# A change to a kernel

A Trainium2 kernel in Tile for eight cores. Each change is traced through the code before it is run; then its result is given, and at the end why.

## The inputs

From the reference program:

~~~python
kernel_name = 'mk_flamingo_gated_d1_seqx_r8_827809'
~~~

The reference program's inputs, by name, type and shape, before any split over the cores:

~~~text
x: bfloat16 [16, 256, 128]
ctx_1024: bfloat16 [16, 1601, 128]
g_xattn: bfloat16 [1]
g_ffn: bfloat16 [1]
L0_xattn_ln_g: bfloat16 [128]
L0_xattn_ln_b: bfloat16 [128]
L0_xattn_cln_g: bfloat16 [128]
L0_xattn_cln_b: bfloat16 [128]
L0_xattn_Wq: bfloat16 [128, 1024]
L0_xattn_Wkv: bfloat16 [128, 128]
L0_xattn_Wo: bfloat16 [1024, 128]
L0_xattn_Wff1: bfloat16 [128, 1024]
L0_xattn_Wff2: bfloat16 [512, 128]
L0_ffn_router_w: bfloat16 [8, 128]
L0_ffn_w1: bfloat16 [8, 128, 512]
L0_ffn_w2: bfloat16 [8, 512, 128]
~~~

## The kernel

This version passes the check below.

~~~python
from collections import deque
import concourse.bass as bass
import concourse.tile as tile
from concourse import mybir
from concourse.masks import make_identity
BF = mybir.dt.bfloat16
F32 = mybir.dt.float32
I32 = mybir.dt.int32
U32 = mybir.dt.uint32
AF = mybir.ActivationFunctionType
OP = mybir.AluOpType
AX = mybir.AxisListType
ET = mybir.EngineType
EPS = 1e-5
def input_shard_spec():
    c = ("core_a", "core_b", "hbm")
    return {"x": (c, None, None), "ctx_1024": (c, None, None)}
def kernel(tc, ins, outs):
    nc = tc.nc
    out = outs[0]
    V, A, G, PE = nc.vector, nc.scalar, nc.gpsimd, nc.tensor
    x, ctx = ins["x"], ins["ctx_1024"]
    with (
        tc.sbuf_pool(name="const", bufs=1) as cp,
        tc.sbuf_pool(name="work", bufs=2) as wp,
        tc.sbuf_pool(name="ptile", bufs=4) as ptp,
        tc.psum_pool(name="ps_s", bufs=2) as ps_s,
        tc.psum_pool(name="ps_o", bufs=2) as ps_o,
        tc.psum_pool(name="ps_m", bufs=2) as ps_m,
        tc.manual_schedule(engines={ET.PE, ET.Activation, ET.DVE, ET.Pool}),
    ):
        xs = cp.tile([128, 2, 2, 128], BF, name="xs")
        cx = cp.tile([128, 2, 12, 128], BF, name="cx")
        cxt = cp.tile([128, 128], BF, name="cxt")
        cxl = cp.tile([2, 128], BF, name="cxl")
        wq = cp.tile([128, 1024], BF, name="wq")
        wkk = cp.tile([128, 128], BF, name="wkk")
        wk2 = cp.tile([128, 128], BF, name="wk2")
        wo = cp.tile([128, 8, 128], BF, name="wo")
        wf1 = cp.tile([128, 1024], BF, name="wf1")
        wf2 = cp.tile([128, 4, 128], BF, name="wf2")
        rw = cp.tile([8, 128], BF, name="rw")
        w1 = cp.tile([128, 8, 512], BF, name="w1")
        w2 = cp.tile([128, 8, 4, 128], BF, name="w2")
        cvec = cp.tile([128, 4], BF, name="cvec")
        ident = cp.tile([128, 128], BF, name="ident")
        gg = cp.tile([128, 2], BF, name="gg")
        def cmain(b):
            return ctx[b, 0:1536, :].rearrange("(p t) d -> p t d", t=12)
        make_identity(nc, ident[:])
        nc.sync.dma_start(out=xs[:, 0], in_=x[0].rearrange("(p j) d -> p j d", j=2))
        nc.sync.dma_start(out=cx[:, 0, 0:4], in_=cmain(0)[:, 0:4])
        for i, n in enumerate(("ln_g", "ln_b", "cln_g", "cln_b")):
            nc.scalar.dma_start(out=cvec[:, i : i + 1], in_=ins["L0_xattn_" + n][:].rearrange("(p o) -> p o", o=1))
        nc.sync.dma_start(out=wkk[:, 0:128], in_=ins["L0_xattn_Wkv"][:, :])
        nc.sync.dma_start(out=wq[:], in_=ins["L0_xattn_Wq"][:, :])
        nc.sync.dma_start(out=cx[:, 0, 4:12], in_=cmain(0)[:, 4:12])
        for b in range(2):
            nc.sync.dma_start(out=cxt[b * 64 : (b + 1) * 64, :], in_=ctx[b, 1536:1600, :])
        nc.sync.dma_start(out=cxl[:], in_=ctx[:, 1600, :])
        nc.sync.dma_start(out=xs[:, 1], in_=x[1].rearrange("(p j) d -> p j d", j=2))
        nc.sync.dma_start(out=cx[:, 1], in_=cmain(1))
        G.dma_start(out=gg[:, 0:1], in_=ins["g_xattn"][:].partition_broadcast(128))
        G.dma_start(out=gg[:, 1:2], in_=ins["g_ffn"][:].partition_broadcast(128))
        nc.sync.dma_start(out=rw[:], in_=ins["L0_ffn_router_w"][:, :])
        nc.sync.dma_start(out=wf1[:], in_=ins["L0_xattn_Wff1"][:, :])
        nc.sync.dma_start(out=wo[:], in_=ins["L0_xattn_Wo"][:, :].rearrange("(c p) d -> p c d", p=128))
        nc.sync.dma_start(out=wf2[:], in_=ins["L0_xattn_Wff2"][:, :].rearrange("(c p) d -> p c d", p=128))
        nc.sync.dma_start(out=w1[:], in_=ins["L0_ffn_w1"][:, :, :].rearrange("e d h -> d e h"))
        for e in range(8):
            nc.sync.dma_start(out=w2[:, e], in_=ins["L0_ffn_w2"][e].rearrange("(c p) d -> p c d", p=128))
        cv32 = cp.tile([128, 4], F32, name="cv32")
        tg = cp.tile([128, 2], F32, name="tg")
        qT = cp.tile([128, 2, 2, 8, 128], BF, name="qT")
        kT = [cp.tile([128, 1536], BF, name=f"kT{b}") for b in range(2)]
        ktt = [cp.tile([128, 64], BF, name=f"ktt{b}") for b in range(2)]
        ktl = [cp.tile([128, 2], BF, name=f"ktl{b}") for b in range(2)]
        va = [cp.tile([128, 12, 65], BF, name=f"va{b}") for b in range(2)]
        vt = [cp.tile([128, 65], BF, name=f"vt{b}") for b in range(2)]
        vl = [cp.tile([128, 65], F32, name=f"vl{b}") for b in range(2)]
        iota = cp.tile([128, 8], F32, name="iota")
        half_neg = cp.tile([128, 1], F32, name="half_neg")
        G.memset(half_neg[:], -0.5)
        for b in range(2):
            G.memset(va[b][:, :, 64:65], 1.0)
            G.memset(vt[b][:, 64:65], 1.0)
            G.memset(vl[b][:, 64:65], 1.0)
            G.memset(ktl[b][:], 0.0)
        for e in range(8):
            G.memset(iota[:, e : e + 1], float(e))
        def ln_stats(srcs, np_=128, eps=EPS, between=None, pool=False, st=None):
            T = len(srcs)
            given = st is not None
            if not given:
                st = wp.tile([128, T, 6], F32, name="ln_st", tag=f"ln_st{T}")
            mv = wp.tile([128, T, 2], F32, name="ln_mv", tag=f"ln_mv{T}", bufs=4)
            rs = wp.tile([128, T], F32, name="ln_rs", tag=f"ln_rs{T}", bufs=4)
            for t, src in enumerate(srcs):
                if not given:
                    V.bn_stats(st[:np_, t], src)
            if between:
                between()
            for t in range(T):
                V.bn_aggr(mv[:np_, t], st[:np_, t])
            vv = wp.tile([128, T], F32, name="ln_vv", tag=f"ln_vv{T}")
            V.tensor_scalar_add(vv[:np_], mv[:np_, :, 1], eps)
            G.tensor_tensor(out=rs[:np_], in0=vv[:np_], in1=half_neg[:np_].to_broadcast([np_, T]), op=OP.pow)
            if not pool:
                return mv, rs
            nm = wp.tile([128, T], F32, name="ln_nm", tag=f"ln_nm{T}")
            V.tensor_scalar(out=nm[:], in0=mv[:, :, 0], scalar1=-1.0, scalar2=None, op0=OP.mult)
            return mv, rs, nm
        def ln_out(z, src, st, t, np_=128):
            mv, rs = st[0], st[1]
            V.tensor_scalar(out=z, in0=src, scalar1=mv[:np_, t, 0:1], scalar2=rs[:np_, t : t + 1], op0=OP.subtract, op1=OP.mult)
        def ln_out_pool(zs, srcs, st, t0):
            mv, rs, nm = st
            for t, (z, src) in enumerate(zip(zs, srcs)):
                G.tensor_scalar(out=z, in0=src, scalar1=nm[:, t0 + t : t0 + t + 1], scalar2=rs[:, t0 + t : t0 + t + 1], op0=OP.add, op1=OP.mult)
        def affine(eng, dst, src, k):
            if eng is A:
                A.activation(out=dst, in_=src, func=AF.Identity, scale=cv32[:, k : k + 1], bias=cv32[:, k + 1 : k + 2])
            else:
                V.tensor_scalar(out=dst, in0=src, scalar1=cv32[:, k : k + 1], scalar2=cv32[:, k + 1 : k + 2], op0=OP.mult, op1=OP.add)
        def copy(eng, dst, src):
            if eng is A:
                A.activation(out=dst, in_=src, func=AF.Copy)
            else:
                V.tensor_copy(dst, src)
        stats = {}
        xnT = cp.tile([128, 2, 2, 128], BF, name="xnT")
        zx = [cp.tile([128, 2, 128], BF, name=f"zx{b}") for b in range(2)]
        zc = [cp.tile([128, 12, 128], BF, name=f"zc{b}") for b in range(2)]
        cnT = [cp.tile([128, 1536], BF, name=f"cnT{b}") for b in range(2)]
        mpool, opool, spool = (ps_m, "m"), (ps_o, "o"), (ps_s, "s")
        def psum(p, shape, dt, name):
            return p[0].tile(shape, dt, name=name, tag=p[1])
        def x_tr(b, j, eng=V):
            pt = ps_m.tile([128, 128], BF, name="pt", tag="m")
            PE.transpose(pt[:], zx[b][:, j], ident[:])
            affine(eng, xnT[:, b, j], pt[:], 0)
        def scaled(eng, dst, src):
            if eng is A:
                A.activation(out=dst, in_=src, func=AF.Copy, scale=0.125)
            else:
                V.tensor_scalar(out=dst, in0=src, scalar1=0.125, scalar2=None, op0=OP.mult)
        def q_proj(b, j, c, engs=(V,), p=mpool):
            n = 4 // len(engs)
            for k, eng in enumerate(engs):
                pq = psum(p, [128, n, 128], F32, "pq")
                for i in range(n):
                    cc = 4 * c + k * n + i
                    PE.matmul(pq[:, i], lhsT=wq[:, cc * 128 : (cc + 1) * 128], rhs=xnT[:, b, j], start=True, stop=True)
                scaled(eng, qT[:, b, j, 4 * c + k * n : 4 * c + (k + 1) * n], pq[:])
        def kv_tr(b, t0, T, eng=V, p=mpool):
            pt = psum(p, [128, 4, 128], BF, "pt4")
            for t in range(T):
                PE.transpose(pt[:, t], zc[b][:, t0 + t], ident[:])
            affine(eng, cnT[b][:, t0 * 128 : (t0 + T) * 128], pt[:, 0:T].rearrange("p j t -> p (j t)"), 2)
        def k_mm(b, t0, T, eng=V, p=mpool):
            pk = psum(p, [128, 512], F32, "pk")
            PE.matmul(pk[:, 0 : T * 128], lhsT=wk2[:], rhs=cnT[b][:, t0 * 128 : (t0 + T) * 128], start=True, stop=True)
            copy(eng, kT[b][:, t0 * 128 : (t0 + T) * 128], pk[:, 0 : T * 128])
        def v_mm(b, t0, T, eng=V, p=mpool):
            pv = psum(p, [128, 4, 64], F32, "pv")
            for t in range(T):
                PE.matmul(pv[:, t], lhsT=cnT[b][:, (t0 + t) * 128 : (t0 + t + 1) * 128], rhs=wkk[:, 64:128], start=True, stop=True)
            copy(eng, va[b][:, t0 : t0 + T, 0:64], pv[:, 0:T])
        zt = cp.tile([128, 128], BF, name="zt")
        zl = cp.tile([2, 128], BF, name="zl")
        cnt = cp.tile([128, 2, 128], BF, name="cnt")
        cnl = cp.tile([128, 2, 128], BF, name="cnl")
        def tail_ln():
            stats["t"] = ln_stats([cxt[:]])
            stats["l"] = ln_stats([cxl[:]], 2)
        def tail_out():
            ln_out(zt[:], cxt[:], stats["t"], 0)
            ln_out(zl[:], cxl[:], stats["l"], 0, 2)
        def tail_tr():
            pt = ps_m.tile([128, 130], BF, name="ptt", tag="m")
            PE.transpose(pt[:, 0:128], zt[:], ident[:])
            PE.transpose(pt[:, 128:130], zl[:], ident[0:2, 0:2])
            for b in range(2):
                affine(V, cnt[:, b, 0:64], pt[:, b * 64 : (b + 1) * 64], 2)
                affine(V, cnl[:, b, 0:1], pt[:, 128 + b : 129 + b], 2)
                G.tensor_copy(cnt[:, b, 64:128], cnt[:, b, 0:64])
                G.tensor_copy(cnl[:, b, 1:128], cnl[:, b, 0:1].to_broadcast([128, 127]))
        def tail_mm(b):
            pk = ps_m.tile([128, 256], F32, name="pkt", tag="m")
            PE.matmul(pk[:, 0:64], lhsT=wk2[:], rhs=cnt[:, b, 0:64], start=True, stop=True)
            PE.matmul(pk[:, 64:65], lhsT=wk2[:], rhs=cnl[:, b, 0:1], start=True, stop=True)
            PE.matmul(pk[:, 128:192], lhsT=cnt[:, b, :], rhs=wkk[:, 64:128], start=True, stop=True)
            PE.matmul(pk[:, 192:256], lhsT=cnl[:, b, :], rhs=wkk[:, 64:128], start=True, stop=True)
            V.tensor_copy(ktt[b][:], pk[:, 0:64])
            V.tensor_copy(ktl[b][0:64, 0:1], pk[0:64, 64:65])
            V.tensor_copy(ktl[b][64:128, 1:2], pk[64:128, 64:65])
            V.tensor_copy(vt[b][:, 0:64], pk[:, 128:192])
            V.tensor_copy(vl[b][:, 0:64], pk[:, 192:256])
        oi = [cp.tile([128, 16, 65], F32, name=f"oi{i}") for i in range(2)]
        base = [cp.tile([128, 16, 65], F32, name=f"base{i}") for i in range(2)]
        on = [cp.tile([128, 16, 64], BF, name=f"on{q}") for q in range(4)]
        plast = [cp.tile([128, 16], F32, name=f"pl{q}") for q in range(4)]
        rec = cp.tile([128, 4, 16, 1], F32, name="rec")
        def qcols(q, c, half):
            return qT[64 * half : 64 * half + 64, q // 2, q % 2, 4 * c : 4 * c + 4, :].rearrange("p h t -> p (h t)")
        def heads(t, c, half):
            return t[:, 8 * c + half : 8 * c + half + 7 : 2]
        def p_last(q):
            ps = ps_m.tile([128, 16], F32, name="psl", tag="m")
            for h in range(8):
                PE.matmul(ps[:, 2 * h : 2 * h + 2], lhsT=qT[:, q // 2, q % 2, h, :], rhs=ktl[q // 2][:], start=True, stop=True)
            src = ps[:]
            if shift["on"]:
                tmp = wp.tile([128, 16], F32, name="pltmp")
                V.tensor_add(tmp[:], ps[:], nmb[q][:])
                src = tmp[:]
            A.activation(out=plast[q][:], in_=src, func=AF.Exp)
            bc = plast[q][:].rearrange("p (h o) -> p h o", o=1).to_broadcast([128, 16, 65])
            G.tensor_mul(base[q % 2][:], bc, vl[q // 2][:].rearrange("p (o d) -> p o d", o=1).to_broadcast([128, 16, 65]))
        def finish_heads(q, c, os_, extra=None):
            tmp = [wp.tile([128, 4, 65], F32, name="otmp", bufs=4) for _ in range(2)]
            for half in range(2):
                V.tensor_add(tmp[half][:], heads(oi[q % 2], c, half), os_[half][:])
            for half in range(2):
                r = heads(rec[:, q], c, half)
                V.reciprocal(r, tmp[half][:, :, 64:65])
                eng = V if q == 3 and c == 1 and half == 0 else G
                eng.tensor_mul(heads(on[q], c, half), tmp[half][:, :, 0:64], r.to_broadcast([128, 4, 64]))
        shift = {"on": False}
        nmb = [cp.tile([128, 16], BF, name=f"nmb{q}") for q in range(4)]
        nrow = cp.tile([1, 4, 16, 128], BF, name="nrow")
        ones = cp.tile([128, 128], BF, name="ones")
        G.memset(ones[:], 1.0)
        def score(dst, lhsT, q, c, half):
            on_ = shift["on"]
            PE.matmul(dst, lhsT=lhsT, rhs=qcols(q, c, half), start=True, stop=not on_)
            if on_:
                n = dst.shape[0]
                PE.matmul(dst.rearrange("p (h t) -> p h t", h=4), lhsT=ones[0:1, 0:n], rhs=heads(nrow[:, q], c, half), start=False, stop=True)
        def row_max(q):
            b, j = q // 2, q % 2
            nm = wp.tile([128, 16], F32, name="nm16")
            for h in range(16):
                r = slice(64 * (h % 2), 64 * (h % 2) + 64)
                lhsT = qT[r, b, j, h // 2, :]
                m2 = wp.tile([128, 2], F32, name="m2")
                s = [ps_s.tile([128, 1024], F32, name="s", tag="s") for _ in range(2)]
                for t in range(3):
                    PE.matmul(s[t // 2][:, (t % 2) * 512 : (t % 2) * 512 + 512], lhsT=lhsT, rhs=kT[b][r, t * 512 : (t + 1) * 512], start=True, stop=True)
                PE.matmul(s[1][:, 512:576], lhsT=lhsT, rhs=ktt[b][r, :], start=True, stop=True)
                PE.matmul(s[1][:, 576:577], lhsT=lhsT, rhs=ktl[b][r, h % 2 : h % 2 + 1], start=True, stop=True)
                V.tensor_reduce(out=m2[:, 0:1], in_=s[0][:], axis=AX.X, op=OP.max)
                V.tensor_reduce(out=m2[:, 1:2], in_=s[1][:, 0:577], axis=AX.X, op=OP.max)
                V.tensor_reduce(out=nm[:, h : h + 1], in_=m2[:], axis=AX.X, op=OP.max)
            V.tensor_scalar(out=nmb[q][:], in0=nm[:], scalar1=-1.0, scalar2=None, op0=OP.mult)
            pt = ps_m.tile([16, 128], BF, name="ptn", tag="m")
            PE.transpose(pt[:], nmb[q][:], ident[:])
            nt = wp.tile([16, 128], BF, name="nt")
            V.tensor_copy(nt[:], pt[:])
            nc.sync.dma_start(out=nrow[:, q].rearrange("o h t -> o (h t)"), in_=nt[:])
        class Tail:
            def __init__(self, q):
                self.q = q
            def qk(self, s):
                kt = ktt[self.q // 2]
                for c in range(2):
                    for half in range(2):
                        score(s[64 * c : 64 * c + 64, half * 512 : (half + 1) * 512], kt[64 * half : 64 * half + 64, :], self.q, c, half)
            def pv(self, p):
                self.part(p, 0)
                return lambda: self.part(p, 1)
            def part(self, p, c):
                q = self.q
                os_ = [ps_m.tile([128, 4, 65], F32, name="om", tag="m") for _ in range(2)]
                r = slice(64 * c, 64 * c + 64)
                for half in range(2):
                    for i in range(4):
                        k = half * 4 + i
                        PE.matmul(os_[half][:, i], lhsT=p[r, k * 128 : (k + 1) * 128], rhs=vt[q // 2][r, :], start=i == 0, stop=True, skip_group_check=True)
                if q == 0 and c == 0:
                    finish_heads(q, c, os_)
                else:
                    for half in range(2):
                        V.tensor_add(heads(oi[q % 2], c, half), heads(base[q % 2], c, half), os_[half][:])
        class Main:
            def __init__(self, q, c, t, os_):
                self.q, self.c, self.t, self.os = q, c, t, os_
            def qk(self, s):
                b = self.q // 2
                for half in range(2):
                    score(s[:, half * 512 : (half + 1) * 512], kT[b][64 * half : 64 * half + 64, self.t * 128 : (self.t + 1) * 128], self.q, self.c, half)
            def pv(self, p):
                q, c, t = self.q, self.c, self.t
                if t == 0:
                    self.os.extend(ps_o.tile([128, 4, 65], F32, name="o", tag="o") for _ in range(2))
                for half in range(2):
                    o = self.os[half]
                    for i in range(4):
                        k = half * 4 + i
                        PE.matmul(o[:, i], lhsT=p[:, k * 128 : (k + 1) * 128], rhs=va[q // 2][:, t], start=t == 0 and i == 0, stop=t == 11, skip_group_check=True)
                if t == 11:
                    if q == 0 and c == 0:
                        for half in range(2):
                            V.tensor_copy(heads(oi[0], c, half), self.os[half][:])
                    else:
                        finish_heads(q, c, self.os)
        def quarter(q):
            steps = []
            for c in range(2):
                os_ = []
                steps += [Main(q, c, t, os_) for t in range(12)]
            steps.insert(20 if q == 0 else 6, Tail(q))
            return steps
        table = {}
        def at(i, fn):
            table.setdefault(i, []).append(fn)
        def run_attention(steps):
            ps = []
            n = len(steps)
            rest = None
            for i in range(n + 2):
                if i < n:
                    s = ps_s.tile([128, 1024], F32, name="s", tag="s")
                    steps[i].qk(s)
                    p = ptp.tile([128, 1024], BF, name="p", tag="p")
                    A.activation(out=p[:], in_=s[:], func=AF.Exp)
                    ps.append(p)
                if rest:
                    rest()
                rest = steps[i - 2].pv(ps[i - 2]) if i >= 2 else None
                for fn in table.pop(i, ()):
                    fn()
            assert not table
        aT = cp.tile([128, 4, 512], BF, name="aT")
        fg = [cp.tile([128, 512], F32, name=f"fg{c}") for c in range(2)]
        fh = [cp.tile([128, 512], F32, name=f"fh{c}") for c in range(2)]
        ft = [cp.tile([128, 512], F32, name=f"ft{c}") for c in range(2)]
        def ff_mm(c):
            ph = ps_m.tile([128, 512], F32, name="ph", tag="m")
            PE.matmul(ph[:], lhsT=wf1[:, c * 128 : (c + 1) * 128], rhs=xnT[:].rearrange("p b j t -> p (b j t)"), start=True, stop=True)
            return ph
        def ff_gate(c):
            ph = ff_mm(4 + c)
            V.tensor_copy(fg[c % 2][:], ph[:])
            A.activation(out=ft[c % 2][:], in_=fg[c % 2][:], func=AF.Tanh, scale=0.5)
        def ff_h(c):
            ph = ff_mm(c)
            V.tensor_mul(fh[c % 2][:], ph[:], fg[c % 2][:])
        def ff_act(c):
            G.tensor_scalar(out=ft[c % 2][:], in0=ft[c % 2][:], scalar1=0.5, scalar2=0.5, op0=OP.mult, op1=OP.add)
            G.tensor_mul(aT[:, c], ft[c % 2][:], fh[c % 2][:])
        x2 = cp.tile([128, 4, 128], F32, name="x2")
        zT = cp.tile([128, 4, 128], BF, name="zT")
        cw = cp.tile([128, 4, 8], F32, name="cw")
        wr = cp.tile([128, 8], BF, name="wr")
        oT = [cp.tile([128, 8, 128], BF, name=f"oT{q}") for q in range(2)]
        z2 = [cp.tile([128, 128], BF, name=f"z2{q}") for q in range(2)]
        def consts2():
            prw = ps_m.tile([128, 8], BF, name="prw", tag="m")
            PE.transpose(prw[:], rw[:], ident[0:8, 0:8])
            V.tensor_copy(wr[:], prw[:])
            A.activation(out=tg[:], in_=gg[:], func=AF.Tanh)
        def o_tr(q, g):
            pt = ps_m.tile([128, 4, 128], BF, name="pto", tag="m")
            for i in range(4):
                c = g * 4 + i
                PE.transpose(pt[:, i], on[q][:, 2 * c : 2 * c + 2, :].rearrange("p h d -> p (h d)"), ident[:])
            V.tensor_copy(oT[q % 2][:, g * 4 : (g + 1) * 4], pt[:])
        def o_proj(q):
            po = ps_m.tile([128, 128], F32, name="po", tag="m")
            for c in range(4):
                PE.matmul(po[:], lhsT=aT[:, c, q * 128 : (q + 1) * 128], rhs=wf2[:, c], start=c == 0, stop=False)
            for c in range(8):
                PE.matmul(po[:], lhsT=oT[q % 2][:, c], rhs=wo[:, c], start=False, stop=c == 7)
            V.scalar_tensor_tensor(out=x2[:, q], in0=po[:], scalar=tg[:, 0:1], in1=xs[:, q // 2, q % 2], op0=OP.mult, op1=OP.add)
        def x2_ln(q):
            stats[q] = ln_stats([x2[:, q]])
        def x2_out(q):
            ln_out(z2[q % 2][:], x2[:, q], stats[q], 0)
        def z_tr(q):
            pt = ps_m.tile([128, 128], BF, name="ptz", tag="m")
            PE.transpose(pt[:], z2[q % 2][:], ident[:])
            V.tensor_copy(zT[:, q], pt[:])
        rt = {}
        def router_a(q):
            pr = ps_m.tile([128, 8], F32, name="pr", tag="m")
            lg = wp.tile([128, 8], F32, name="lg")
            mx = wp.tile([128, 8], F32, name="mx")
            ix = wp.tile([128, 8], U32, name="ix")
            fx = wp.tile([128, 8], F32, name="fx")
            e = wp.tile([128, 8], F32, name="re")
            t = wp.tile([128, 8], F32, name="rt")
            k = wp.tile([128, 8], F32, name="rk")
            sm = wp.tile([128, 4], F32, name="rsm")
            rt[q] = (lg, fx, e, t, k, sm)
            PE.matmul(pr[:], lhsT=zT[:, q], rhs=wr[:], start=True, stop=True)
            V.tensor_copy(lg[:], pr[:])
            V.max(mx[:], lg[:])
            V.max_index(ix[:], mx[:], lg[:])
            V.tensor_copy(fx[:], ix[:])
            V.tensor_scalar(out=lg[:], in0=lg[:], scalar1=mx[:, 0:1], scalar2=None, op0=OP.subtract)
        def router_b(q):
            lg, fx, e, t, k, sm = rt[q]
            A.activation(out=t[:], in_=lg[:], func=AF.Tanh, scale=0.5)
        def router_c(q):
            lg, fx, e, t, k, sm = rt[q]
            V.tensor_scalar(out=e[:], in0=t[:], scalar1=-1.0, scalar2=1.0, op0=OP.mult, op1=OP.add)
            V.reciprocal(e[:], e[:])
            V.scalar_tensor_tensor(out=e[:], in0=t[:], scalar=1.0, in1=e[:], op0=OP.add, op1=OP.mult)
            V.tensor_scalar(out=k[:], in0=iota[:], scalar1=fx[:, 0:1], scalar2=None, op0=OP.is_equal)
            V.scalar_tensor_tensor(out=k[:], in0=iota[:], scalar=fx[:, 1:2], in1=k[:], op0=OP.is_equal, op1=OP.add)
            V.tensor_mul(t[:], k[:], e[:])
            V.tensor_reduce(out=sm[:, 0:1], in_=e[:], axis=AX.X, op=OP.add)
            V.tensor_reduce(out=sm[:, 1:2], in_=t[:], axis=AX.X, op=OP.add)
            V.scalar_tensor_tensor(out=sm[:, 2:3], in0=sm[:, 0:1], scalar=1e-9, in1=sm[:, 1:2], op0=OP.mult, op1=OP.add)
            V.reciprocal(sm[:, 3:4], sm[:, 2:3])
            V.tensor_scalar(out=cw[:, q], in0=t[:], scalar1=sm[:, 3:4], scalar2=tg[:, 1:2], op0=OP.mult, op1=OP.mult)
        mine = cp.tile([128, 4, 128], BF, name="mine")
        def moe_first(qs, e):
            n = len(qs)
            rhs = zT[:, qs[0] : qs[0] + n].rearrange("p q t -> p (q t)")
            g = wp.tile([128, 4, n * 128], BF, name="gl", tag=f"gl{n}", bufs=3)
            per = 1 if n > 2 else 4 // n
            for hh in range(4 // (2 * per)) if per < 4 else range(1):
                s = ps_s.tile([128, 2, 512], F32, name="mh", tag="s")
                for bank in range(2 if per < 4 else 1):
                    for i in range(per):
                        c = (hh * 2 + bank) * per + i
                        PE.matmul(s[:, bank, i * n * 128 : (i + 1) * n * 128], lhsT=w1[:, e, c * 128 : (c + 1) * 128], rhs=rhs, start=True, stop=True)
                if per == 4:
                    A.activation(out=g[:].rearrange("p c t -> p (c t)"), in_=s[:, 0], func=AF.Gelu)
                else:
                    A.activation(out=g[:, hh * 2 * per : (hh + 1) * 2 * per].rearrange("p (k c) t -> p k (c t)", k=2), in_=s[:, :, 0 : per * n * 128], func=AF.Gelu)
            return g
        def moe_second(qs, e, g):
            n = len(qs)
            y = ps_o.tile([128, n, 128], F32, name="my", tag="o")
            for i in range(n):
                for c in range(4):
                    PE.matmul(y[:, i], lhsT=g[:, c, i * 128 : (i + 1) * 128], rhs=w2[:, e, c], start=c == 0, stop=c == 3)
            for i in range(n):
                q = qs[i]
                dst = x2[:, q]
                if e == 7:
                    dst = wp.tile([128, 128], BF, name="mine_v")[:] if shift["on"] else mine[:, q]
                V.scalar_tensor_tensor(out=dst, in0=y[:, i], scalar=cw[:, q, e : e + 1], in1=x2[:, q], op0=OP.mult, op1=OP.add)
                if e == 7 and shift["on"]:
                    G.tensor_copy(mine[:, q], dst)
        every = [cp.tile([128, 8, 2, 128], BF, name=f"every{b}") for b in range(2)]
        def gather(pieces):
            shared = [every[b][:, :, j : j + n] for b, j, n in pieces]
            with tc.collective(replica_groups=[list(range(8))], shared_outs=shared, sems=1) as cc:
                (recv,) = cc.sems
                for (b, j, n), dst in zip(pieces, shared):
                    q = 2 * b + j
                    cc.remote_dma_broadcast_einops(dst.rearrange("p r q d -> p r (q d)"), mine[:, q : q + n].rearrange("p q d -> p (q d)"), remote_sem=recv, repeat="R p f -> S p R f")
                cc.wait_inc(recv, 16 * len(pieces), acquire=shared)
        def store(b):
            dst = out[:, :, :].rearrange("(r b) (p j) d -> b p r (j d)", b=2, j=2)
            nc.sync.dma_start(out=dst[b], in_=every[b][:].rearrange("p r j d -> p r (j d)"))
        def moe(groups, pre={}, post={}):
            pend = deque()
            for k, (qs, e) in enumerate([(qs, e) for qs in groups for e in range(8)]):
                g = moe_first(qs, e)
                if k in pre:
                    pre[k]()
                while len(pend) > (k > 1):
                    moe_second(*pend.popleft())
                pend.append((qs, e, g))
                if k in post:
                    post[k]()
            while pend:
                moe_second(*pend.popleft())
        flag = cp.tile([1, 1], I32, name="flag")
        def check_sums():
            ok = wp.tile([128, 64], F32, name="ok")
            okm = wp.tile([128, 1], BF, name="okm")
            r = rec[:].rearrange("p q h o -> p (q h o)")
            V.tensor_scalar(out=ok[:], in0=r, scalar1=1e30, scalar2=None, op0=OP.is_lt)
            V.scalar_tensor_tensor(out=ok[:], in0=r, scalar=1e-30, in1=ok[:], op0=OP.is_gt, op1=OP.mult)
            V.tensor_reduce(out=okm[:], in_=ok[:], axis=AX.X, op=OP.min)
            return okm
        def sum_flag(okm):
            pf = ps_m.tile([1, 1], F32, name="pf", tag="m")
            PE.matmul(pf[:], lhsT=okm[:], rhs=ones[:, 0:1], start=True, stop=True)
            V.tensor_scalar(out=flag[:], in0=pf[:], scalar1=127.5, scalar2=None, op0=OP.is_lt)
        def base_q0():
            for half in range(2):
                dst = heads(oi[0], 0, half)
                G.tensor_add(dst, dst, heads(base[0], 0, half))
        def attention():
            run_attention(quarter(0) + quarter(1) + quarter(2) + quarter(3))
        post_steps = (lambda q: o_tr(q, 0), lambda q: o_tr(q, 1), o_proj, x2_ln, x2_out, z_tr, router_a, router_b, router_c)
        def again():
            for q in range(4):
                row_max(q)
            shift["on"] = True
            p_last(0)
            p_last(1)
            at(18, base_q0)
            at(36, lambda: p_last(2))
            at(62, lambda: p_last(3))
            attention()
            for q in range(4):
                for fn in post_steps:
                    fn(q)
            moe([[0, 1], [2], [3]])
        EPS2 = EPS * EPS / (1.0 + EPS)
        def ctx_stats(b, t0, T):
            stats[b, t0] = ln_stats([cx[:, b, t0 + t] for t in range(T)], pool=T == 4)
        def ctx_out(b, t0, nv, np_):
            src = [cx[:, b, t0 + t] for t in range(nv + np_)]
            z = [zc[b][:, t0 + t] for t in range(nv + np_)]
            if np_:
                ln_out_pool(z[nv:], src[nv:], stats[b, t0], nv)
            for t in range(nv):
                ln_out(z[t], src[t], stats[b, t0], t)
        warm = cp.tile([128, 512], BF, name="warm")
        V.memset(warm[:], 0.0)
        for _ in range(8):
            pw = ps_s.tile([128, 512], F32, name="pw", tag="s")
            PE.matmul(pw[:], lhsT=warm[:, 0:128], rhs=warm[:], start=True, stop=True)
        def gain_x():
            V.tensor_scalar(out=cv32[:, 0:1], in0=cvec[:, 0:1], scalar1=(1.0 + EPS) ** -0.5, scalar2=None, op0=OP.mult)
            V.tensor_copy(cv32[:, 1:2], cvec[:, 1:2])
        stx = ln_stats([xs[:, 0, 0], xs[:, 0, 1]], eps=EPS2, pool=True)
        ctx_stats(0, 0, 2)
        gain_x()
        ln_out(zx[0][:, 0], xs[:, 0, 0], stx, 0)
        stats[0, 2] = ln_stats([cx[:, 0, 2], cx[:, 0, 3]], between=lambda: ctx_out(0, 0, 2, 0))
        V.tensor_copy(cv32[:, 2:4], cvec[:, 2:4])
        A.activation(out=wk2[:, 0:64], in_=wkk[:, 0:64], func=AF.Copy)
        A.activation(out=wk2[:, 64:128], in_=wkk[:, 0:64], func=AF.Copy)
        x_tr(0, 0, A)
        q_proj(0, 0, 0, (A, A), p=spool)
        kv_tr(0, 0, 2, V, p=opool)
        k_mm(0, 0, 2, A, p=mpool)
        part = {}
        def stats_part(key, srcs, first):
            if first:
                part[key] = wp.tile([128, 4, 6], F32, name="ln_st", tag="ln_st4")
            for t, src in srcs:
                V.bn_stats(part[key][:, t], src)
        stats_part(1, [(t, cx[:, 0, 4 + t]) for t in range(4)], True)
        ctx_out(0, 2, 2, 0)
        stats[0, 4] = ln_stats([None] * 4, pool=True, st=part[1], between=lambda: kv_tr(0, 2, 2, V, p=opool))
        v_mm(0, 0, 2, V)
        def kv_group(b, t0, i, j, k):
            at(i, lambda: kv_tr(b, t0, 4))
            at(j, lambda: k_mm(b, t0, 4))
            at(k, lambda: v_mm(b, t0, 4))
        at(0, lambda: k_mm(0, 2, 2))
        def warm_pe():
            pw = ps_m.tile([128, 512], F32, name="pwm", tag="m")
            PE.matmul(pw[:], lhsT=warm[:, 0:128], rhs=warm[:], start=True, stop=True)
        at(0, lambda: stats_part(2, [(t, cx[:, 0, 8 + t]) for t in range(2)], True))
        at(0, lambda: ctx_out(0, 4, 2, 2))
        at(1, lambda: v_mm(0, 2, 2))
        at(2, lambda: kv_tr(0, 4, 4))
        at(2, lambda: stats_part(2, [(t, cx[:, 0, 8 + t]) for t in range(2, 4)], False))
        at(3, lambda: k_mm(0, 4, 4))
        def g3_stats():
            stats[0, 8] = ln_stats([None] * 4, pool=True, st=part[2])
        at(3, g3_stats)
        at(4, lambda: v_mm(0, 4, 4))
        at(4, lambda: ctx_out(0, 8, 2, 2))
        at(5, lambda: ln_out_pool([zx[0][:, 1]], [xs[:, 0, 1]], stx, 1))
        kv_group(0, 8, 6, 7, 8)
        for i in (1, 2, 4, 5):
            at(i, warm_pe)
        at(9, lambda: q_proj(0, 0, 1))
        at(10, tail_ln)
        at(12, tail_out)
        at(14, tail_tr)
        at(15, lambda: tail_mm(0))
        at(16, lambda: x_tr(0, 1))
        at(17, lambda: p_last(0))
        at(18, base_q0)
        at(18, lambda: q_proj(0, 1, 0))
        at(20, lambda: q_proj(0, 1, 1))
        at(24, lambda: p_last(1))
        at(25, consts2)
        def x1_stats():
            stats["x"] = ln_stats([xs[:, 1, 0], xs[:, 1, 1]], eps=EPS2)
        def x1_out():
            for j in range(2):
                ln_out(zx[1][:, j], xs[:, 1, j], stats["x"], j)
        at(16, x1_stats)
        at(19, x1_out)
        at(28, lambda: [x_tr(1, j) for j in range(2)])
        def ctx_half(b, t0, half):
            stats_part((b, t0), [(t, cx[:, b, t0 + t]) for t in range(2 * half, 2 * half + 2)], half == 0)
        def ctx_end(b, t0):
            stats[b, t0] = ln_stats([None] * 4, pool=True, st=part[b, t0])
        for t0, (h0, h1, end, o, tr, k, v) in ((0, (24, 25, 27, 29, 31, 32, 35)), (4, (29, 30, 31, 33, 36, 37, 38)), (8, (32, 35, 37, 38, 41, 42, 43))):
            at(tr, lambda t0=t0: kv_tr(1, t0, 4))
            at(k, lambda t0=t0: k_mm(1, t0, 4))
            at(v, lambda t0=t0: v_mm(1, t0, 4))
            at(h0, lambda t0=t0: ctx_half(1, t0, 0))
            at(h1, lambda t0=t0: ctx_half(1, t0, 1))
            at(end, lambda t0=t0: ctx_end(1, t0))
            at(o, lambda t0=t0: ctx_out(1, t0, 2, 2))
        at(44, lambda: tail_mm(1))
        for c in range(2):
            at(45 + c, lambda c=c: q_proj(1, 0, c))
            at(61 + 2 * c, lambda c=c: q_proj(1, 1, c))
        at(48, lambda: p_last(2))
        at(74, lambda: p_last(3))
        for c, (a, b, d) in enumerate(((47, 49, 51), (50, 52, 54), (53, 55, 56), (56, 57, 60))):
            at(a, lambda c=c: ff_gate(c))
            at(b, lambda c=c: ff_h(c))
            at(d, lambda c=c: ff_act(c))
        for q, when in ((0, (60, 62, 65, 66, 68, 70, 71, 72, 75)), (1, (66, 67, 69, 70, 73, 76, 77, 78, 81)), (2, (79, 80, 82, 83, 86, 88, 90, 92, 95))):
            for i, fn in zip(when, post_steps):
                at(i, lambda fn=fn, q=q: fn(q))
        attention()
        moe(
            [[0, 1], [2], [3]],
            {},
            {2: lambda: (o_tr(3, 0), o_tr(3, 1)), 3: lambda: (o_proj(3), x2_ln(3), stats.update(ok=check_sums())), 5: lambda: (x2_out(3), sum_flag(stats["ok"])), 6: lambda: z_tr(3), 7: lambda: router_a(3), 9: lambda: (router_b(3), router_c(3))},
        )
        redo = nc.values_load(flag[0:1, 0:1], min_val=0, max_val=1)
        with tc.If(redo > 0):
            again()
        gather([(0, 0, 2)])
        store(0)
        gather([(1, 0, 1)])
        gather([(1, 1, 1)])
        store(1)
~~~

## The check

Each version is built for the chip and then run in the instruction-level simulator with its race detector on. The run must end, and the outputs must be finite and agree with the reference within bounds. A version can fail by a data race, a semaphore race, a deadlock, NaN or inf, wrong values, a read of memory that it has not written, or a refusal by the build. The simulator fills memory that was never written with NaN and refuses most reads of bytes that still belong to an earlier tile. Tile gives a tile its slot at its first write; tiles of one tag take their slots in the order in which the code first writes them, while other ready work may be reordered; a deadlock over slots is found when the kernel is built.

## Change 1, to the kernel above

~~~diff
--- before.py
+++ after.py
@@ -381,8 +381,8 @@
             pt = ps_m.tile([128, 128], BF, name="ptz", tag="m")
             PE.transpose(pt[:], z2[q % 2][:], ident[:])
             V.tensor_copy(zT[:, q], pt[:])
-        rt = {}
-        def router_a(q):
+        router_ops = {}
+        def router_start(q):
             pr = ps_m.tile([128, 8], F32, name="pr", tag="m")
             lg = wp.tile([128, 8], F32, name="lg")
             mx = wp.tile([128, 8], F32, name="mx")
@@ -392,29 +392,36 @@
             t = wp.tile([128, 8], F32, name="rt")
             k = wp.tile([128, 8], F32, name="rk")
             sm = wp.tile([128, 4], F32, name="rsm")
-            rt[q] = (lg, fx, e, t, k, sm)
             PE.matmul(pr[:], lhsT=zT[:, q], rhs=wr[:], start=True, stop=True)
             V.tensor_copy(lg[:], pr[:])
-            V.max(mx[:], lg[:])
-            V.max_index(ix[:], mx[:], lg[:])
-            V.tensor_copy(fx[:], ix[:])
-            V.tensor_scalar(out=lg[:], in0=lg[:], scalar1=mx[:, 0:1], scalar2=None, op0=OP.subtract)
+            router_ops[q] = deque((
+                lambda: V.max(mx[:], lg[:]),
+                lambda: V.max_index(ix[:], mx[:], lg[:]),
+                lambda: V.tensor_copy(fx[:], ix[:]),
+                lambda: V.tensor_scalar(out=lg[:], in0=lg[:], scalar1=mx[:, 0:1], scalar2=None, op0=OP.subtract),
+                lambda: A.activation(out=t[:], in_=lg[:], func=AF.Tanh, scale=0.5),
+                lambda: V.tensor_scalar(out=e[:], in0=t[:], scalar1=-1.0, scalar2=1.0, op0=OP.mult, op1=OP.add),
+                lambda: V.tensor_scalar(out=k[:], in0=iota[:], scalar1=fx[:, 0:1], scalar2=None, op0=OP.is_equal),
+                lambda: V.reciprocal(e[:], e[:]),
+                lambda: V.scalar_tensor_tensor(out=k[:], in0=iota[:], scalar=fx[:, 1:2], in1=k[:], op0=OP.is_equal, op1=OP.add),
+                lambda: V.scalar_tensor_tensor(out=e[:], in0=t[:], scalar=1.0, in1=e[:], op0=OP.add, op1=OP.mult),
+                lambda: V.tensor_mul(t[:], k[:], e[:]),
+                lambda: V.tensor_reduce(out=sm[:, 0:1], in_=e[:], axis=AX.X, op=OP.add),
+                lambda: V.tensor_reduce(out=sm[:, 1:2], in_=t[:], axis=AX.X, op=OP.add),
+                lambda: V.scalar_tensor_tensor(out=sm[:, 2:3], in0=sm[:, 0:1], scalar=1e-9, in1=sm[:, 1:2], op0=OP.mult, op1=OP.add),
+                lambda: V.reciprocal(sm[:, 3:4], sm[:, 2:3]),
+                lambda: V.tensor_scalar(out=cw[:, q], in0=t[:], scalar1=sm[:, 3:4], scalar2=tg[:, 1:2], op0=OP.mult, op1=OP.mult),
+            ))
+        def router_go(q, n):
+            for _ in range(n):
+                router_ops[q].popleft()()
+        def router_a(q):
+            router_start(q)
+            router_go(q, 4)
         def router_b(q):
-            lg, fx, e, t, k, sm = rt[q]
-            A.activation(out=t[:], in_=lg[:], func=AF.Tanh, scale=0.5)
+            router_go(q, 1)
         def router_c(q):
-            lg, fx, e, t, k, sm = rt[q]
-            V.tensor_scalar(out=e[:], in0=t[:], scalar1=-1.0, scalar2=1.0, op0=OP.mult, op1=OP.add)
-            V.reciprocal(e[:], e[:])
-            V.scalar_tensor_tensor(out=e[:], in0=t[:], scalar=1.0, in1=e[:], op0=OP.add, op1=OP.mult)
-            V.tensor_scalar(out=k[:], in0=iota[:], scalar1=fx[:, 0:1], scalar2=None, op0=OP.is_equal)
-            V.scalar_tensor_tensor(out=k[:], in0=iota[:], scalar=fx[:, 1:2], in1=k[:], op0=OP.is_equal, op1=OP.add)
-            V.tensor_mul(t[:], k[:], e[:])
-            V.tensor_reduce(out=sm[:, 0:1], in_=e[:], axis=AX.X, op=OP.add)
-            V.tensor_reduce(out=sm[:, 1:2], in_=t[:], axis=AX.X, op=OP.add)
-            V.scalar_tensor_tensor(out=sm[:, 2:3], in0=sm[:, 0:1], scalar=1e-9, in1=sm[:, 1:2], op0=OP.mult, op1=OP.add)
-            V.reciprocal(sm[:, 3:4], sm[:, 2:3])
-            V.tensor_scalar(out=cw[:, q], in0=t[:], scalar1=sm[:, 3:4], scalar2=tg[:, 1:2], op0=OP.mult, op1=OP.mult)
+            router_go(q, 11)
         mine = cp.tile([128, 4, 128], BF, name="mine")
         def moe_first(qs, e):
             n = len(qs)
@@ -617,7 +624,7 @@
         moe(
             [[0, 1], [2], [3]],
             {},
-            {2: lambda: (o_tr(3, 0), o_tr(3, 1)), 3: lambda: (o_proj(3), x2_ln(3), stats.update(ok=check_sums())), 5: lambda: (x2_out(3), sum_flag(stats["ok"])), 6: lambda: z_tr(3), 7: lambda: router_a(3), 9: lambda: (router_b(3), router_c(3))},
+            {2: lambda: (o_tr(3, 0), o_tr(3, 1)), 3: lambda: (o_proj(3), x2_ln(3), stats.update(ok=check_sums())), 5: lambda: (x2_out(3), sum_flag(stats["ok"])), 6: lambda: z_tr(3), 7: lambda: router_start(3)} | {k: (lambda n=n: router_go(3, n)) for k, n in zip((8, 9, 10, 12, 13, 14, 15, 16, 17, 18, 19, 20), (1, 1, 2, 1, 2, 2, 1, 2, 1, 1, 1, 1))},
         )
         redo = nc.values_load(flag[0:1, 0:1], min_val=0, max_val=1)
         with tc.If(redo > 0):
~~~

### Trace

1. The hunks in order.
 - Hunk 1 replaces the dict `rt` with `router_ops` and renames the first part of `router_a` to `router_start`. It touches the PSUM tag "m" tile `pr` and the `work` tiles `lg, mx, ix, fx, re, rt, rk, rsm`.
 - Hunk 2 stores sixteen router instructions as lambdas in a deque per `q`. It adds `router_go(q, n)` and rebuilds `router_a/b/c` as 4, 1 and 11 pops. The last lambda writes `cw[:, q]`.
 - Hunk 3 changes the `post` dict of the final `moe` call. The entries 7 and 9 for quarter 3 become `router_start(3)` at 7 and pops at 8, 9, 10 and 12 to 20.
 - No pool, shape, semaphore or DMA is added.

2. Closures. Each call of `router_start` makes new local tiles, and the lambdas bind that call's `lg, mx, ix, fx, e, t, k, sm, q`. The name `k` inside the lambdas is the tile of `router_start`, not the `k` of the dict comprehension in the `moe` call, which lives in another scope. The comprehension binds `n` by `lambda n=n`, and `moe` calls `post[k]()` with no argument, so each pop count is its own. The binding closes here.

3. Pop counts. The deque holds max, max_index, copy, subtract (4), tanh (1), then e, k, reciprocal, k, e, mul, reduce, reduce, stt, reciprocal, cw (11): sixteen in all. `router_a` 4 + `router_b` 1 + `router_c` 11 = 16, which empties it for quarters 0 to 2 and in `again()`. In the `moe` call the counts 1+1+2+1+2+2+1+2+1+1+1+1 also sum to 16, over twelve keys. No `popleft` on an empty deque occurs.

4. Does the new order inside `router_c` alter a value? The first `is_equal` into `k` now stands before `V.reciprocal(e[:], e[:])`. It reads `iota` and `fx`, neither of which that reciprocal touches. The second `k` instruction still follows the first, and the `e` update still follows the reciprocal. `V.tensor_mul(t[:], k[:], e[:])` comes after all readers of the old `t`. Values for quarters 0 to 2 are unchanged.

5. Slots. The tags `lg`, `mx`, `rsm` and the rest have two buffers in `wp`. Quarters 0, 1 and 2 finish their routers at steps 75, 81 and 95 of the attention, and quarter 3 takes the fourth use. After that nothing on the main path asks for these tags, so the longer life of the quarter 3 tiles blocks nobody. The tile `pr` is read by `V.tensor_copy(lg[:], pr[:])` within `router_start`, so its PSUM slot is not held longer. No slot cycle arises from the spread.

6. Where does each pop land in `moe`? The enumeration of `[[0, 1], [2], [3]]` gives `k` 0 to 7 for quarters 0 and 1, 8 to 15 for quarter 2, and 16 to 23 for quarter 3 with `e = k - 16`. With the printed counts:
 - 8: max. 9: max_index. 10: copy to `fx` and subtract. 12: tanh.
 - 13: first `e` and first `k`. 14: reciprocal and second `k`. 15: second `e`.
 - 16: the product into `t` and the reduction of `e`. 17: the reduction of `t`.
 - 18: the weighted sum into `sm[:, 2:3]`. 19: reciprocal into `sm[:, 3:4]`. 20: the write of `cw[:, 3]`.
 Within the chain each reader follows its writer, `router_start` at 7 follows `z_tr(3)` at 6, and key 11 is merely absent.

7. When is `cw[:, 3]` first read? Its reader is in `moe_second`: `scalar=cw[:, q, e : e + 1]`. The loop runs `moe_first`, then `while len(pend) > (k > 1): moe_second(*pend.popleft())`, then the append, then `post[k]()`.
 - k = 0: `pend` is empty; after the append it holds entry 0.
 - k = 1: the limit is False, that is 0, so entry 0 is popped; after the append it holds entry 1.
 - k = 2: the limit is 1 and the length 1, so nothing is popped; it then holds 1 and 2.
 - k = 3: the length 2 exceeds 1, so entry 1 is popped; it then holds 2 and 3.
 - Middle trip k = 10: entry 8 is popped, which is quarter 2, expert 0. Its weights come from step 95 of the attention, so they exist.
 - k = 18: entry 16 is popped, which is `([3], 0, g)`, before `post[18]`.
 - After k = 23, entries 22 and 23 are drained.

8. The comparison of steps 6 and 7. At k = 18 `moe_second([3], 0, g)` reads `cw[:, 3, 0:1]`. At k = 19 entry 17 reads `cw[:, 3, 1:2]`. At k = 20 entry 18 reads `cw[:, 3, 2:3]`, still ahead of `post[20]`. The write into `cw[:, 3]` is emitted only in `post[20]`. Three experts are therefore read before the write in program order. Before the change the write stood in `post[9]`, nine trips ahead of the first read.

9. Could another line have filled those bytes earlier? `cw` is a `const` tile with one buffer, allocated once as `[128, 4, 8]` fp32. Its only writer is the last router lambda at `cw[:, q]`. Quarters 0, 1 and 2 write slices 0, 1 and 2; no memset covers it. The other run for quarter 3 is in `again()`, after the whole `moe` call and under `tc.If(redo > 0)`. Slice 3 is unwritten when entry 16 reads it.

10. Could scheduling put the write first? Dependencies follow the order in which the code names accesses, so a read traced before a write makes the write wait for the read. The write and the read are both VectorE instructions, and the `engines` set of `tc.manual_schedule` includes DVE. Nothing inverts them, so the fault holds on every schedule, and no data race results since the later write is ordered behind the reads.

11. The consequence. The bytes hold the NaN fill. The instruction computes `y * cw + x2` into `x2[:, 3]`, so NaN would flow through the later experts into `mine[:, 3]` and the gather. The first event is the operand read of unwritten memory; the NaN is its effect.

12. Weighing. The closures, pop counts, reordered operations and slots all hold. The deciding fault is the read of `cw[:, 3, 0:1]` at k = 18 against a sole write at k = 20, certain on every schedule. The forecast is a read of memory never written, with NaN in the output as the other face of the same fault.

Verdict before the run: it reads memory that it has not written, or goes out of bounds (chance of passing: 3 in 100).

### Result

The version read memory that it had not written, or went out of bounds.

~~~text
concourse.bass_interp.WorkerFailure: Worker process crashed during simulation: 1 (exit code 1), 2 (exit code 1), 3 (exit code 1), 4 (exit code 1), 5 (exit code 1), 6 (exit code 1), 7 (exit code 1), 8 (exit code 1)
Worker 1 raised RuntimeError: Attempt to read data for sbuf tensor cw_237 (id: 78) accessed memory that's uninitialized
(The other workers' errors are in this exception's `raised`, and on stderr.)
~~~

## Trying a fix

Steps 7 to 9 already found this fault. The message's `cw_237` is the tile `cw`: its slice 3 is read at k = 18, while `post[20]` holds the only write. All 8 workers report it. A repair must write `cw[:, 3]` by `post[17]`.

~~~diff
--- before.py
+++ after.py
@@ -625,5 +625,5 @@
             [[0, 1], [2], [3]],
             {},
-            {2: lambda: (o_tr(3, 0), o_tr(3, 1)), 3: lambda: (o_proj(3), x2_ln(3), stats.update(ok=check_sums())), 5: lambda: (x2_out(3), sum_flag(stats["ok"])), 6: lambda: z_tr(3), 7: lambda: router_start(3)} | {k: (lambda n=n: router_go(3, n)) for k, n in zip((8, 9, 10, 12, 13, 14, 15, 16, 17, 18, 19, 20), (1, 1, 2, 1, 2, 2, 1, 2, 1, 1, 1, 1))},
+            {2: lambda: (o_tr(3, 0), o_tr(3, 1)), 3: lambda: (o_proj(3), x2_ln(3), stats.update(ok=check_sums())), 5: lambda: (x2_out(3), sum_flag(stats["ok"])), 6: lambda: z_tr(3), 7: lambda: router_start(3)} | {k: (lambda n=n: router_go(3, n)) for k, n in zip((8, 9, 10, 11, 12, 13, 14, 15, 16, 17), (1, 1, 2, 1, 2, 2, 2, 2, 2, 1))},
         )
         redo = nc.values_load(flag[0:1, 0:1], min_val=0, max_val=1)
~~~

Ten keys, 8 to 17, now pop 1+1+2+1+2+2+2+2+2+1 = 16 instructions, so the deque empties and `post[17]` writes `cw[:, 3]` before k = 18 pops entry 16. The order within the chain is unchanged, with the tanh at 11 between the subtraction at 10 and its first reader at 12. No tile or slot is added. The remaining risk is a second fault that the early stop hid; none shows in the printed lines. Chance of passing: 95 in 100.

The patched version passed the check.

The run confirms the new order; the patched version was not run on a chip. The patch cures the fault, giving up the spread over twelve keys for ten. "All 8 workers report it" says more than the message shows: eight workers exited, but only Worker 1's error is printed. "the only write" leaves out the later `again()`. "must write `cw[:, 3]` by `post[17]`" is too narrow, since `pre[18]` also runs before that read. No other place needs mending.

## Why change 1 failed

Dependencies follow trace order, so a hook that fills an operand has to stand before the call that reads it. The rule comes from `moe`: the pending entry is popped before `post[k]()`, so a `post` hook on a trip is too late for that trip's read. Before the change `post[9]` ran the whole `router_c(3)`.

A chip would be harmed too (not run): the first three experts of quarter 3 would be scaled by whatever SBUF held, and the wrong `x2[:, 3]` would reach `mine` and the gather.

The trace in hindsight. The forecast was right. Steps 6 to 8 decided it, by setting the trip of the write against the trip of the first read, and step 9 excluded any other writer ahead of that read. The result settles that the checker stops at the `cw` read itself, before any NaN in an output is reported. The patched version keeps `router_start`, the lambdas and the pop total, and its pass agrees with steps 2 to 5 on binding, counts and slots.

To carry over. When a chain of instructions is spread over the trips of a software-pipelined loop, compute the trip of its last write and the trip of the first delayed consumer, including the hook's place within the trip.
